# A change to a kernel

A Trainium2 kernel in raw Bass for eight cores. Each change is traced through the code before it is run; then its result is given, and at the end why.

## The inputs

The reference program's inputs, by name, type and shape, before any split over the cores:

~~~text
x: float32 [8, 64, 512]
ctx_1024: float32 [8, 1024, 256]
L0_xattn_Wq: float32 [512, 2048]
L0_xattn_Wk: float32 [256, 2048]
L0_xattn_Wv: float32 [256, 2048]
L0_xattn_Wo: float32 [2048, 512]
L0_xattn_gq: float32 [128]
L0_xattn_gk: float32 [128]
L0_attn_W_in: float32 [512, 512]
L0_attn_W_gate: float32 [2048, 512]
L0_attn_b_gate: float32 [2048]
L0_attn_rms_w: float32 [128]
L0_attn_W_out: float32 [512, 512]
L0_ffn_attn_norm_w: float32 [512]
L0_ffn_q_w: float32 [2048, 512]
L0_ffn_k_w: float32 [512, 512]
L0_ffn_v_w: float32 [512, 512]
L0_ffn_o_w: float32 [512, 2048]
L0_ffn_q_norm_w: float32 [128]
L0_ffn_k_norm_w: float32 [128]
L0_ffn_ffn_norm_w: float32 [512]
L0_ffn_gate_w: float32 [8, 512]
L0_ffn_wg: float32 [8, 352, 512]
L0_ffn_wu: float32 [8, 352, 512]
L0_ffn_wd: float32 [8, 512, 352]
L1_xattn_Wq: float32 [512, 512]
L1_xattn_bq: float32 [512]
L1_xattn_Wk: float32 [256, 512]
L1_xattn_bk: float32 [512]
L1_xattn_Wv: float32 [256, 512]
L1_xattn_bv: float32 [512]
L1_xattn_Wkv_dca: float32 [256, 1024]
L1_xattn_bkv_dca: float32 [1024]
L1_xattn_qn_w: float32 [32]
L1_xattn_qn_b: float32 [32]
L1_xattn_kn_w: float32 [32]
L1_xattn_kn_b: float32 [32]
L1_xattn_kn_dca_w: float32 [32]
L1_xattn_kn_dca_b: float32 [32]
L1_xattn_Wo: float32 [512, 512]
L1_xattn_bo: float32 [512]
L1_attn_wq: float32 [512, 512]
L1_attn_bq: float32 [512]
L1_attn_wk: float32 [512, 512]
L1_attn_bk: float32 [512]
L1_attn_wv: float32 [512, 512]
L1_attn_bv: float32 [512]
L1_attn_wo: float32 [512, 512]
L1_attn_bo: float32 [512]
L1_ffn_ln_w: float32 [512]
L1_ffn_ln_b: float32 [512]
L1_ffn_W1: float32 [2048, 512]
L1_ffn_b1: float32 [2048]
L1_ffn_W2: float32 [512, 2048]
L1_ffn_b2: float32 [512]
~~~

## The kernel

This version passes the check below. Parts that the changes do not touch are left out, as marked.

~~~python
from contextlib import ExitStack
import concourse.bass as bass
import numpy as np
from concourse import mybir
F32 = mybir.dt.float32
F32R = mybir.dt.float32r
BF16 = mybir.dt.bfloat16
I32 = mybir.dt.int32
ALU = mybir.AluOpType
ACT = mybir.ActivationFunctionType
AX = mybir.AxisListType
CORES = 8
P = 128
T, D = 64, 512
FC = D // P
KEYS, C = 1024, 256
KT, CC = KEYS // P, C // P
H = 16
PAIRS = H // 2
HD0, HD1 = 128, 32
N0, N1 = H * HD0, H * HD1
NG = N0 // 512
RING = 4
QUARTERS = 4
HG = 512 // HD0
DCA = 16
G = 4
NH = 4
E, I = 8, 352
IH = I // 2
IC, IR = 4, I // 4
SLOTS, EARLY = 5, 3
DH = D // 2
LOWEST = -3.0e38
THIRD_ORDER = 3.0 / 8.0
MXB = 32
ROUNDER = 1.5 * 2.0 ** 23
PARTS, PART = 8, 4 * D
PART_SLOTS = 3
HF = 4 * D // 2
EARLY_VALUES = 2
HC = H // 4
(B_ATT0, B_CELL, B_CAUSAL, B_EXPERTS, B_ATT1, B_LINEAR, B_MX) = range(7)
class Steps:
    def __init__(self, sem):
        self.sem, self.n = sem, 0
    def link(self, eng, ins):
        self.n += 1
        ins.then_inc(self.sem, 1)
        eng.wait_ge(self.sem, self.n)
class Kit:
    def __init__(self, nc, dram):
        self.nc, self.dram = nc, dram
        self.buf, self.loaded = {}, {}
        self.sems, self.used, self.spent = [], set(), []
        self.dve = Steps(nc.alloc_semaphore("dve_step"))
    def sem(self, name):
        self.sems.append(self.nc.alloc_semaphore(name))
        return self.sems[-1]
    def close(self):
        self.spent = self.sems + [self.loaded.pop(name) for name in sorted(self.used)]
        self.sems, self.used = [], set()
    def clear_spent(self):
        self.nc.clear_and_free_semaphores(self.spent)
        self.spent = []
    def ps(self, name, shape, ctx, dt=F32):
        return ctx.enter_context(self.nc.psum_tensor("ps_" + name, shape, dt))
    def load(self, sp, name, src=None, dst=None, as_name=None):
        key = as_name or name
        self.loaded[key] = self.nc.alloc_semaphore("loaded_" + key)
        sp.dma_start(self.buf[name][:] if dst is None else dst,
                     self.dram[name] if src is None else src).then_inc(self.loaded[key], 16)
    def arrived(self, eng, *names):
        for name in names:
            self.used.add(name)
            eng.wait_ge(self.loaded[name], 16)
def place(k, ctx, buffers):
    nc = k.nc
    base, top = -(-nc.sbuf_base // 64) * 64, nc.sbuf_top
    ctx.enter_context(nc.sbuf_tensor("sb_all", [P, (top - base) // 4 - 16], F32))
    size_of = {F32: 4, F32R: 4, BF16: 2}
    sizes = {b[0]: -(-int(np.prod(b[1][1:])) * size_of[b[2]] // 64) * 64 for b in buffers}
    def addresses(order):
        placed, at_of = [], {}
        for name, _, _, first, last in sorted(buffers, key=order):
            at = base
            for low, high in sorted((low, high) for low, high, f, l in placed if f <= last and first <= l):
                if at + sizes[name] <= low:
                    break
                at = max(at, high)
            placed.append((at, at + sizes[name], first, last))
            at_of[name] = at
        return max(high for _, high, _, _ in placed), at_of
# ... lines 94 to 237 left out
def shared_rooms(k):
# ... lines 239 to 267 left out
    b["l0a_w_in"], b["l0a_w_out"] = [b["l0x_fold_room"][:, i * 2048:(i + 1) * 2048].rearrange("p (f n) -> p f n", f=FC) for i in range(2)]
def wait(eng, sem, value):
    if value > 0:
        eng.wait_ge(sem, value)
def rsqrt(k, dve, y, v, t):
    nv, link = k.nc.vector, k.dve.link
    column = len(v.shape) == 2 and v.shape[1] == 1
    def weigh():
        if column:
            link(dve, nv.tensor_scalar(t, y, v, y, ALU.mult, ALU.mult))
        else:
            link(dve, nv.tensor_tensor(t, y, y, ALU.mult))
            link(dve, nv.tensor_tensor(t, t, v, ALU.mult))
# ... lines 281 to 289 left out
    nv, link = k.nc.vector, k.dve.link
# ... lines 291 to 304 left out
    nv, link = k.nc.vector, k.dve.link
    small = k.buf["ln_small"]
    parts, stats, v, t, inverse, both = small[:, 0:6], small[:, 6:8], small[:, 8:9], small[:, 9:10], small[:, 10:11], small[:, 11:12]
# ... lines 308 to 317 left out
def products(pe, out, pairs):
    for n, (lhsT, rhs) in enumerate(pairs):
        last = pe.matmul(out, lhsT, rhs, start=(n == 0), stop=(n == len(pairs) - 1))
    return last
def split_pairs(a, b):
    return [(a[0], b[0]), (a[0], b[1]), (a[1], b[0])]
def keep_warm(k, pe, bank, n):
    ident = k.buf["ident"][:]
    for _ in range(n):
        pe.matmul(bank[:, 0:2 * P], ident, ident.unsqueeze(1).to_broadcast([P, 2, P]), start=True, stop=True)
def tokens_to_features(k, pe, out, xn):
    for f in range(FC):
        last = pe.transpose(out[:, f * T:(f + 1) * T], xn[:, f * P:(f + 1) * P], k.buf["ident"][0:T, 0:T])
    return last
def packed(pe, out, x, weight, n, first, width):
    for c in range(n):
        for half in range(2):
            part = weight[c] if isinstance(weight, list) else weight[:, c]
            last = pe.matmul(out[half * T:(half + 1) * T, :], x[:, c, :], part[:, first[half]:first[half] + width],
                             start=(c == 0), stop=(c == n - 1))
    return last
def output_rows(pe, bank, x, weight, n):
    return packed(pe, bank[:, 0:DH], x, weight, n, (0, DH), DH)
def add_rows(nv, x, bank):
    for half in range(2):
        last = nv.tensor_tensor(x[:, half * DH:(half + 1) * DH], x[:, half * DH:(half + 1) * DH], bank[half * T:(half + 1) * T, 0:DH], ALU.add)
    return last
def turn(k, pe, out, rows, n):
    for i in range(n):
        last = pe.transpose(out[:, i * P:(i + 1) * P], rows[:, i * P:(i + 1) * P], k.buf["ident"][:])
    return last
def halves_first(t):
    return t.rearrange("p (a j) t -> p j a t", a=2)
def flat(bank):
    return bank[:, 0:FC * T].rearrange("p (f n) -> p f n", f=FC)
def attend0_block(k):
    nc, b = k.nc, k.buf
    with ExitStack() as ctx:
# ... lines 356 to 360 left out
        S = lambda what: k.sem("att0_" + what)
# ... lines 362 to 367 left out
        scores_done, scaled, maxed, top_turned, top_ready, top_read, spread = (
            S("scores_done"), S("scaled"), S("maxed"), S("top_turned"), S("top_ready"), S("top_read"), S("spread"))
# ... lines 370 to 372 left out
        z, zmax, top, rk = b["att0_z"], b["att0_zmax"], b["att0_top"], b["rk0"]
# ... lines 374 to 377 left out
        def keys_of(part, c, t):
            return part[:, t // 2, c, (t % 2) * P:(t % 2 + 1) * P]
        def slot(half, t):
            return ps[:, 4 + t % 4, :] if half == 0 else ps[:, t % 2, :]
        with nc.Block() as block:
            @block.sync
            def _(sp):
                def load_ctx(q):
                    k.load(sp, "ctxT", k.dram["ctxT_parts"][q], b["ctxT"][:, q], f"ctxT_quarter{q}")
                def load_weights(g):
                    k.load(sp, "l0x_wk", k.dram["l0x_wk"][g], b["l0x_wk"][:, g], f"l0x_wk{g}")
                def load(*names):
                    for name in names:
                        k.load(sp, name, dst=b[name])
# ... lines 392 to 413 left out
            def _(pool):
# ... lines 415 to 424 left out
                for half in range(2):
                    for t in range(1, KT):
                        pool.wait_ge(exp_done, half * KT + t + 1)
                        wait(pool, added, half * (KT - 1) + t - 1)
                        before = z[:, half, 0, :] if t == 1 else zmax[:, half, :]
                        ng.tensor_tensor(zmax[:, half, :], before, z[:, half, t, :], ALU.add).then_inc(added, 1)
            @block.tensor
            def _(pe):
                def key_norms(n):
                    g, t = divmod(n, KT)
                    if t == 0:
                        pe.wait_ge(weights_split, g + 1)
                    if g == 0 and t % 2 == 0:
                        pe.wait_ge(ctx_split, t // 2 + 1)
                    wait(pe, squared, n - RING + 1)
                    pairs = []
                    for c in range(CC):
                        pairs += split_pairs([keys_of(x, c, t) for x in (th, tl)], [x[:, g % 2, c, :] for x in (wh, wl)])
                    products(pe, ps[:, n % RING, :], pairs).then_inc(keys_done, 1)
                def scores(half, t):
                    if half == 0:
                        wait(pe, scaled, t - 3)
                    else:
                        wait(pe, scaled, KT + t - 1 if t > 1 else 0)
                    pairs = []
                    for c in range(CC):
                        pairs += split_pairs([keys_of(x, c, t) for x in (th, tl)], [x[:, half, c, :] for x in (b["rows0_hi"], b["rows0_lo"])])
                    products(pe, slot(half, t), pairs).then_inc(scores_done, 1)
                def turn_max(half):
                    pe.wait_ge(maxed, (half + 1) * (KT - 1))
                    wait(pe, top_read, half)
                    turn(k, pe, ps_top, zmax[:, half, :], 4).then_inc(top_turned, 1)
                def spread_max(half):
                    pe.wait_ge(top_ready, half + 1)
                    for i in range(4):
                        last = pe.matmul(ps_max[half][:, i * P:(i + 1) * P], top[:, half, i:i + 1].to_broadcast([P, P]), b["ident"][:], start=True, stop=True)
                    last.then_inc(spread, 1)
                def weigh(half, t):
                    pe.wait_ge(exp_done, half * KT + t + 1)
                    for c in range(CC):
                        last = pe.matmul(out_banks[half][:, c, :], b["ctxK"][:, t, c * P:(c + 1) * P], z[:, half, t, :], start=(t == 0), stop=(t == KT - 1))
                    if t == KT - 1:
                        last.then_inc(means_done, 1)
                def add_up(half):
                    pe.wait_ge(added, (half + 1) * (KT - 1))
                    wait(pe, sums_read, half)
                    for i in range(4):
                        last = pe.matmul(ps_sum[:, 4 * half + i:4 * half + i + 1], zmax[:, half, i * P:(i + 1) * P], b["ones"][:], start=True, stop=True)
                    last.then_inc(sums_done, 1)
                for n in range(units):
# ... lines 475 to 489 left out
                    if n == 20:
                        k.arrived(pe, "l0x_wkT")
                        for half in range(2):
                            pe.wait_ge(qT_ready, 2 if half else 1)
                            for c in range(CC):
                                for i in range(8):
# ... lines 496 to 522 left out
            def _(act):
                activation = nc.scalar.activation
                def high_ctx(q):
                    k.arrived(act, f"ctxT_quarter{q}")
                    activation(th[:, q], b["ctxT"][:, q], ACT.Identity).then_inc(ctx_high, 1)
                def high_w(g):
                    k.arrived(act, f"l0x_wk{g}")
                    wait(act, keys_done, KT * (g - 1))
                    activation(wh[:, g % 2], b["l0x_wk"][:, g], ACT.Identity).then_inc(weights_high, 1)
                high_ctx(0)
# ... lines 533 to 536 left out
                for n in range(units):
                    act.wait_ge(keys_done, n + 1)
                    wait(act, summed, n - RING + 1)
                    activation(b["kn_squares"][:, n % RING, :], ps[:, n % RING, :], ACT.Square).then_inc(squared, 1)
                    if n in (KT, 2 * KT):
# ... lines 542 to 558 left out
                def exponentials(half, t):
                    act.wait_ge(lowered, half * KT + t + 1)
                    activation(z[:, half, t, :], z[:, half, t, :], ACT.Exp).then_inc(exp_done, 1)
# ... lines 562 to 571 left out
            def _(dve):
                nv, link = nc.vector, k.dve.link
                def low_ctx(q):
                    dve.wait_ge(ctx_high, q + 1)
                    nv.tensor_tensor(tl[:, q], b["ctxT"][:, q], th[:, q].bitcast(F32), ALU.subtract).then_inc(ctx_split, 1)
                def add_squares(n):
                    g, t = divmod(n, KT)
                    dve.wait_ge(squared, n + 1)
                    nv.tensor_reduce(b["kn_ss"][:, t, HG * g:HG * (g + 1)],
                                     b["kn_squares"][:, n % RING, :].rearrange("p (h d) -> p h d", d=HD0), AX.X, ALU.add).then_inc(summed, 1)
                def key_roots(g):
                    dve.wait_ge(summed, KT * (g + 1))
                    v, y, tmp = [x[:, :, HG * g:HG * (g + 1)] for x in (b["kn_ss"], rk, b["kn_root"])]
                    link(dve, nv.tensor_scalar(v, v, 1.0 / HD0, 1e-5, ALU.mult, ALU.add))
                    rsqrt(k, dve, y, v, tmp)
                def scale_scores(half, t):
                    dve.wait_ge(scores_done, half * KT + t + 1)
                    nv.tensor_tensor(in_heads(z[:, half, t, :]), in_heads(slot(half, t)),
                                     rk[:, t, 8 * half:8 * half + 8].unsqueeze(2).to_broadcast([P, 8, T]), ALU.mult).then_inc(scaled, 1)
                    if t:
                        dve.wait_ge(scaled, half * KT + t + 1)
                        wait(dve, maxed, half * (KT - 1) + t - 1)
                        before = z[:, half, 0, :] if t == 1 else zmax[:, half, :]
                        nv.tensor_tensor(zmax[:, half, :], before, z[:, half, t, :], ALU.max).then_inc(maxed, 1)
                def read_top(half):
                    dve.wait_ge(top_turned, half + 1)
                    nv.tensor_reduce(top[:, half, :], ps_top.rearrange("p (i n) -> p i n", i=4), AX.X, ALU.max).then_inc(top_ready, 1)
                    dve.wait_ge(top_ready, half + 1)
                    dve.sem_inc(top_read, 1)
                def lower(half, t):
                    if t == 0:
                        dve.wait_ge(spread, half + 1)
                    nv.tensor_tensor(z[:, half, t, :], z[:, half, t, :], ps_max[half], ALU.subtract).then_inc(lowered, 1)
                def shares(half):
                    dve.wait_ge(sums_done, half + 1)
                    link(dve, nv.reciprocal(share[:, 4 * half:4 * half + 4], ps_sum[:, 4 * half:4 * half + 4]))
                    dve.sem_inc(sums_read, 1)
# ... lines 609 to 656 left out
def cell_block(k):
    nc, b = k.nc, k.buf
    with ExitStack() as ctx:
# ... lines 660 to 665 left out
        S = lambda what: k.sem("cell_" + what)
# ... lines 667 to 676 left out
            def _(sp):
                for name in ("l1x_wk", "l1x_bk", "l0f_aux", "l0f_gate_w"):
                    k.load(sp, name)
                for i in range(2):
                    k.load(sp, "l0f_wqk", k.dram["l0f_wqk"][:, 2 * i:2 * i + 2, :],
                           b[f"wqk_room{i}"][:].rearrange("p (f n) -> p f n", f=2), f"l0f_wqk{i}")
                k.load(sp, "l0f_wv", dst=b["l0f_wv"])
                for name in ("l1x_ctx_dca", "l1x_wdk", "l1x_bk_dca", "l1x_norm_vecs"):
                    k.load(sp, name)
                sp.wait_ge(out_done, 1)
                k.load(sp, "l0f_wo", dst=b["l0f_wo"])
                load_expert(k, sp, 0)
            @block.gpsimd
            def _(pool):
                k.clear_spent()
# ... lines 692 to 811 left out
def load_expert(k, sp, e):
    slot = e % SLOTS
    k.load(sp, "l0f_up", k.dram["l0f_up"][e], k.buf[f"l0f_up{slot}"][:], f"up{e}")
    k.load(sp, "l0f_down", k.dram["l0f_down"][e], k.buf[f"l0f_down{slot}"][:], f"down{e}")
def load_part(k, sp, i):
    k.load(sp, "l1f_part", k.dram["l1f_w"][i], k.buf[f"l1f_part{i % PART_SLOTS}"][:], f"part{i}")
def exponents(k, dve, i):
    nv, link = k.nc.vector, k.dve.link
    top, inverse = [k.buf[f"l1f_{what}{i % 2}"] for what in ("part_top", "part_inverse")]
    raw = k.buf[f"l1f_part{i % PART_SLOTS}"]
    k.arrived(dve, f"part{i}")
    link(dve, nv.tensor_reduce(top[:], in_blocks(raw[:]), AX.X, ALU.max, apply_absolute_value=True))
    link(dve, nv.tensor_scalar(top[:], top[:], 2.0 ** -120, None, ALU.max))
    link(dve, nv.tensor_scalar(top[:].bitcast(I32), top[:].bitcast(I32), 0x7F800000, None, ALU.bitwise_and))
    return nv.tensor_scalar(inverse[:].bitcast(I32), top[:].bitcast(I32), -1.0, float(260 << 23), ALU.mult, ALU.add)
def block_scale(k, i, out):
    return k.nc.vector.tensor_scalar(out, k.buf[f"l1f_part_top{i % 2}"][:], -2.0 ** -6, None, ALU.mult)
class PartSteps:
    def __init__(self, k):
        self.rounders_ready, self.exps_ready, self.scaled, self.shifted, self.rounded = (
            k.sem("part_" + what) for what in ("rounders_ready", "exps_ready", "scaled", "shifted", "rounded"))
def part_of(k, i):
    return k.buf[f"l1f_part{i % PART_SLOTS}"][:]
def scale_part(k, pool, steps, i):
    pool.wait_ge(steps.exps_ready, i + 1)
    inverse = k.buf[f"l1f_part_inverse{i % 2}"][:].unsqueeze(2).to_broadcast([P, PART // MXB, MXB])
    k.nc.gpsimd.tensor_tensor(in_blocks(part_of(k, i)), in_blocks(part_of(k, i)), inverse, ALU.mult).then_inc(steps.scaled, 1)
def round_part(k, act, steps, i):
    raw, rounders = part_of(k, i), k.buf["l1f_rounders"]
    act.wait_ge(steps.rounders_ready, 2)
    act.wait_ge(steps.scaled, i + 1)
    k.nc.scalar.activation(raw, raw, ACT.Identity, bias=rounders[:, 0:1]).then_inc(steps.shifted, 1)
    act.wait_ge(steps.shifted, i + 1)
    k.nc.scalar.activation(raw, raw, ACT.Relu, bias=rounders[:, 1:2], scale=-1.0).then_inc(steps.rounded, 1)
def causal_block(k, steps):
    nc, b = k.nc, k.buf
    A = H + G
    R = A // 2
    with ExitStack() as ctx:
# ... lines 851 to 854 left out
        S = lambda what: k.sem("l0f_" + what)
# ... lines 856 to 878 left out
        with nc.Block() as block:
            @block.sync
            def _(sp):
                for e in range(1, EARLY):
                    load_expert(k, sp, e)
                for i in range(2):
                    load_part(k, sp, i)
                sp.wait_ge(qk_done, 3)
                for e in range(EARLY, SLOTS):
                    load_expert(k, sp, e)
                sp.wait_ge(v_done, 1)
                load_part(k, sp, 2)
            @block.gpsimd
            def _(pool):
                ng = nc.gpsimd
                swap, mask, before = b["l0f_swap"], b["l0f_mask"], b["l0f_before"]
                k.clear_spent()
                ng.memset(apart[:], 0.0).then_inc(apart_zeroed, 1)
                ng.memset(swap[:], 0.0).then_inc(zeroed, 1)
                ng.memset(mask[:], 0.0).then_inc(zeroed, 1)
                ng.memset(before[:], 1.0).then_inc(zeroed, 1)
                pool.wait_ge(zeroed, 3)
                for n, base in enumerate((64, -64)):
# ... lines 902 to 904 left out
                for n, half in enumerate((mask[0:T, :], mask[T:, :])):
                    ng.affine_select(out=half, in_=half, compare_op=ALU.is_ge, fill=LOWEST, base=0,
                                     pattern=[[-1, T]], channel_multiplier=1).then_inc(const_ready, 1)
                    pool.wait_ge(const_ready, n + 3)
                ng.affine_select(out=before[:], in_=before[:], compare_op=ALU.is_ge, fill=0.0, base=-1,
                                 pattern=[[1, E], [-1, E]], channel_multiplier=0).then_inc(const_ready, 1)
                for n, (first, last) in enumerate(parts):
# ... lines 912 to 1060 left out
def quantise(k, dve, x, out, y, small):
    nv, link = k.nc.vector, k.dve.link
    p, n = x.shape[0], x.shape[1]
    top, inverse = small[0:p, 0, 0:n], small[0:p, 1, 0:n]
    over = lambda v: v.unsqueeze(2).to_broadcast([p, n, MXB])
    link(dve, nv.tensor_reduce(top, x, AX.X, ALU.max, apply_absolute_value=True))
    link(dve, nv.tensor_scalar(top, top, 2.0 ** -120, None, ALU.max))
    link(dve, nv.tensor_scalar(top.bitcast(I32), top.bitcast(I32), 0x7F800000, None, ALU.bitwise_and))
    link(dve, nv.tensor_scalar(inverse.bitcast(I32), top.bitcast(I32), -1.0, float(260 << 23), ALU.mult, ALU.add))
# ... lines 1070 to 1073 left out
def in_blocks(v):
    return v.rearrange("p (n m) -> p n m", m=MXB)
def experts_block(k, steps):
    nc, b = k.nc, k.buf
    with ExitStack() as ctx:
# ... lines 1079 to 1084 left out
        S = lambda what: k.sem("moe_" + what)
# ... lines 1086 to 1100 left out
        with nc.Block() as block:
            @block.sync
            def _(sp):
                def part(i):
                    wait(sp, part_done, i - PART_SLOTS + 1)
                    load_part(k, sp, i)
                k.load(sp, "ctxT1", k.dram["ctxT"])
# ... lines 1108 to 1119 left out
            def _(pool):
                k.clear_spent()
                for i in range(2, PARTS):
                    scale_part(k, pool, steps, i)
                pool.wait_ge(rk_ready, 1)
                for t in range(0, KT // 2, 2):
                    normalise_keys(k, t).then_inc(keys_normed, 1)
            @block.tensor
            def _(pe):
                def up(e):
                    k.arrived(pe, f"up{e}")
                    wait(pe, inner_ready, e - 1)
                    packed(pe, ps_u[:, e % 2, 0:I], b["l0f_h2T"], up_cols(e), FC, (0, I), I).then_inc(up_done, 1)
                def turn_inner(e):
                    pe.wait_ge(inner_ready, e + 1)
                    wait(pe, innerT_ready, e)
                    for j in range(2):
                        last = pe.transpose(ps_i[0:IR, e % 2, j * P:(j + 1) * P], inner[:, e % 2, j * IR:(j + 1) * IR], b["ident"][:])
                    last.then_inc(inner_turned, 1)
                def down(e):
                    k.arrived(pe, f"down{e}")
                    pe.wait_ge(innerT_ready, e + 1)
                    for c in range(IC):
                        for half in range(2):
                            last = pe.matmul(ps_d[half * T:(half + 1) * T, 0:DH], innerT[:, e % 2, c % 2, (c // 2) * T:(c // 2 + 1) * T],
                                             down_rows(e)[:, c, half * DH:(half + 1) * DH], start=(e == 0 and c == 0), stop=(e == E - 1 and c == IC - 1))
                    last.then_inc(down_done, 1)
                def turn_part(i):
                    pe.wait_ge(part_done, i + 1)
                    wait(pe, stored, i)
                    for r in range(4):
                        for c in range(4):
                            dst = ps_w[:, c, r, :] if i < 4 else ps_w[:, r, c, :]
                            last = pe.transpose(dst, quant[i % 2][:, (4 * r + c) * P:(4 * r + c + 1) * P], ident16[:])
                    last.then_inc(turned, 1)
                def keys(t):
                    if t == 0:
                        k.arrived(pe, "ctxT1")
                        pe.wait_ge(route_shifted, 1)
                    wait(pe, keys_stored, t)
                    products(pe, ps_l[:], [(b["ctxT1"][:, c, t * P:(t + 1) * P], b["l1x_wk"][:, c, :]) for c in range(CC)]).then_inc(keys_done, 1)
                k.arrived(pe, "l0f_gate_w")
# ... lines 1162 to 1179 left out
            def _(act):
                activation = nc.scalar.activation
                def store_part(i):
                    act.wait_ge(turned, i + 1)
                    if i < 4:
                        dst, src = w1T[:, :, i * D:(i + 1) * D], ps_w[:].rearrange("p c r n -> p c (r n)")
                    else:
                        dst, src = w2T[:, :, (i - 4) * P:(i - 3) * P], ps_w[:].rearrange("p r c n -> p (r c) n")
                    activation(dst, src, ACT.Identity).then_inc(stored, 1)
                activation(ident16[:], b["ident"][:], ACT.Identity).then_inc(ident_copied, 1)
                def square_keys(t):
                    act.wait_ge(keys_stored, t + 1)
                    wait(act, keys_summed, t)
                    activation(b["l1x_squares"][:], b["l1x_keys"][:, t, :], ACT.Square).then_inc(keys_squared, 1)
                def up_tanh(e):
                    act.wait_ge(up_done, e + 1)
                    wait(act, inner_turned, e - 1)
                    activation(inner[:, e % 2], ps_u[:, e % 2, 0:IH], ACT.Tanh, scale=0.5).then_inc(tanh_done, 1)
                act.wait_ge(route_shifted, 1)
                activation(b["l0f_route"][:, 0], b["l0f_route"][:, 0], ACT.Exp).then_inc(route_exp, 1)
                up_tanh(0)
                for e in range(E):
                    if e + 1 < E:
                        up_tanh(e + 1)
                    act.wait_ge(inner_turned, e + 1)
                    wait(act, down_done, e - 1)
                    activation(innerT[:, e % 2], ps_i[0:IR, e % 2, 0:2 * P].rearrange("p (j n) -> p j n", j=2), ACT.Identity).then_inc(innerT_ready, 1)
                    if e:
# ... lines 1208 to 1219 left out
            def _(dve):
                nv, link = nc.vector, k.dve.link
                def finish(i):
                    dve.wait_ge(steps.rounded, i + 1)
                    wait(dve, scale_ready, i - 1)
                    wait(dve, turned, i - 1)
                    nv.scalar_tensor_tensor(in_blocks(quant[i % 2][:]), in_blocks(part_of(k, i)), -127.0, over(scales[i % 2]), ALU.add, ALU.mult).then_inc(part_done, 1)
                for i in range(2):
# ... lines 1228 to 1251 left out
                def store_keys(t):
                    dve.wait_ge(keys_done, t + 1)
                    nv.tensor_tensor(b["l1x_keys"][:, t, :], ps_l[:], b["l1x_bk"][:], ALU.add).then_inc(keys_stored, 1)
                def sum_keys(t):
                    dve.wait_ge(keys_squared, t + 1)
                    sum_squares(k, t).then_inc(keys_summed, 1)
# ... lines 1258 to 1282 left out
def value_rows(k, pe, out, t):
    return products(pe, out, [(k.buf["ctxT1"][:, c, t * P:(t + 1) * P], k.buf["l1x_wv"][:, c, :]) for c in range(CC)])
def sum_squares(k, t):
    return k.nc.vector.tensor_reduce(k.buf["l1x_ss"][:, t, :], k.buf["l1x_squares"][:].rearrange("p (h d) -> p h d", d=HD1), AX.X, ALU.add)
def key_scales(k, dve, tiles, scratch):
    ss, rk = k.buf["l1x_ss"], k.buf["l1x_rk"]
    k.dve.link(dve, k.nc.vector.tensor_scalar(ss[:, tiles], ss[:, tiles], 1.0 / HD1, 1e-6, ALU.mult, ALU.add))
    rsqrt(k, dve, rk[:, tiles], ss[:, tiles], scratch[:, tiles])
def normalise_keys(k, t):
    view = k.buf["l1x_keys"][:, t:t + 2, :].rearrange("p t (h d) -> p (t h) d", d=HD1)
    scale = k.buf["l1x_rk"][:, t:t + 2, :].rearrange("p t h -> p (t h)").unsqueeze(2).to_broadcast([P, 2 * H, HD1])
    return k.nc.gpsimd.tensor_tensor(view, view, scale, ALU.mult)
def centre_heads(k, dve, x, tmp, small, eps):
    nv, link = k.nc.vector, k.dve.link
    p, n, d = x.shape
    mean, var = [small[0:p, i, 0:n] for i in range(2)]
    link(dve, nv.tensor_reduce(mean, x, AX.X, ALU.add))
    link(dve, nv.tensor_scalar(mean, mean, 1.0 / d, None, ALU.mult))
    link(dve, nv.tensor_tensor(x, x, mean.unsqueeze(2).to_broadcast([p, n, d]), ALU.subtract))
    link(dve, nv.tensor_tensor(tmp, x, x, ALU.mult))
    link(dve, nv.tensor_reduce(var, tmp, AX.X, ALU.add))
    link(dve, nv.tensor_scalar(var, var, 1.0 / d, eps, ALU.mult, ALU.add))
def scale_heads(k, dve, x, small):
    p, n, d = x.shape
    var, y, t = [small[0:p, i, 0:n] for i in range(1, 4)]
    rsqrt(k, dve, y, var, t)
    k.dve.link(dve, k.nc.vector.tensor_tensor(x, x, y.unsqueeze(2).to_broadcast([p, n, d]), ALU.mult))
def attend1_block(k):
    nc, b = k.nc, k.buf
    with ExitStack() as ctx:
# ... lines 1313 to 1321 left out
        S = lambda what: k.sem("l1x_" + what)
# ... lines 1323 to 1327 left out
        dca_scores, dca_shifted, dca_exp, dca_prob, pT_done, pT_ready, d_done, own_ready = (
            S("dca_scores"), S("dca_shifted"), S("dca_exp"), S("dca_prob"), S("dca_pT_done"), S("dca_pT_ready"), S("d_done"), S("own_ready"))
        scores_done, copied, maxed, top_turned, top_read, top_ready, spread = (
            S("scores_done"), S("copied"), S("maxed"), S("top_turned"), S("top_read"), S("top_ready"), S("spread"))
        lowered, exp_done, values_done, added, sums_done = S("lowered"), S("exp_done"), S("values_done"), S("added"), S("sums_done")
        q, a, tmp, small, apart, prob = b["l1x_q"], b["l1x_a"], b["l1x_tmp"], b["l1x_small"], b["l1x_keys_apart"], b["l1x_prob"]
        keys, keyT, values, rows, z, zmax = b["l1x_keys"], b["l1x_keyT"], b["l1x_values"], b["l1x_rows_apart"], b["l1x_z"], b["l1x_zmax"]
        top, total, share = b["l1x_top"], b["l1x_zmax"], b["l1x_share"]
        own, heads = b["l1x_own_heads"], b["l1x_heads"]
        qn_w, qn_b, kn_w = [b["l1x_norm_vecs"][:, i, :].unsqueeze(1).to_broadcast([P, PAIRS, HD1]) for i in range(3)]
        order = list(range(1, KT)) + [0]
        first_late = KT // 2
        cut = lambda t: slice(t * P, (t + 1) * P)
        in_heads = lambda v: v.rearrange("p (c j n) -> p c j n", c=2, j=4)
        turned = lambda bank: bank[:, 0:DH].rearrange("p (j a t) -> p j a t", j=2, a=2)
        def rows_part(j):
            part = slice(HD1 * j, HD1 * (j + 1))
            return halves_first(rows[part, :, j, :]), turned(ps_a[part])
        def slot(half, i):
            banks = score_banks[half]
            return ps[:, banks[i % len(banks)], :]
        with nc.Block() as block:
            @block.sync
            def _(sp):
                for name in ("l1x_bo", "l1x_wo", "l1a_vecs", "l1a_own", "l1a_bo", "l1a_wk", "l1a_wv"):
                    k.load(sp, name)
            @block.gpsimd
            def _(pool):
# ... lines 1356 to 1361 left out
                pool.wait_ge(rk_ready, 1)
                pool.wait_ge(q_ready, 1)
                for t in range(KT // 2, KT, 2):
                    normalise_keys(k, t).then_inc(normed, 1)
                for half, many in enumerate((KT, first_late)):
                    for i in range(1, many):
                        pool.wait_ge(exp_done, half * KT + i + 1)
                        wait(pool, added, half * (KT - 1) + i - 1)
                        first = z[:, half, order[0], :] if i == 1 else total[:, half, :]
                        ng.tensor_tensor(total[:, half, :], first, z[:, half, order[i], :], ALU.add).then_inc(added, 1)
            @block.tensor
            def _(pe):
                def values_of(n):
                    if n > 2:
                        pe.wait_ge(v_stored, n)
                    value_rows(k, pe, ps[:, value_banks[n], :], EARLY_VALUES + n).then_inc(v_done, 1)
                def turn_keys(i):
                    t = order[i]
                    if t >= KT // 2:
                        pe.wait_ge(normed, (t - KT // 2) // 2 + 1)
                    wait(pe, keyT_ready, i - 1)
                    turn(k, pe, ps[:, 4 + i % 2, :], keys[:, t, :], HC).then_inc(keyT_done, 1)
                def scores(half, i):
                    t, n = order[i], half * KT + i
                    if half == 0:
                        pe.wait_ge(keyT_ready, i + 1)
                        wait(pe, copied, i - 1)
                    else:
                        wait(pe, copied, KT - 1 + i if i < 2 else KT + i - 2)
                    for c in range(2):
                        last = pe.matmul(slot(half, i)[:, c * 256:(c + 1) * 256], keyT[:, 2 * half + c, cut(t)],
                                         rows[:, 2 * half + c].rearrange("p j n -> p (j n)"), start=True, stop=True)
                    last.then_inc(scores_done, 1)
                def turn_max(half):
                    pe.wait_ge(maxed, (half + 1) * (KT - 1))
                    wait(pe, top_read, half)
                    turn(k, pe, ps_top, zmax[:, half, :], 4).then_inc(top_turned, 1)
                def spread_max(half):
                    pe.wait_ge(top_ready, half + 1)
                    for i in range(4):
                        last = pe.matmul(ps_max[half][:, cut(i)], top[:, half, i:i + 1].to_broadcast([P, P]), b["ident"][:], start=True, stop=True)
                    last.then_inc(spread, 1)
                def weigh(half, i):
                    t = order[i]
                    pe.wait_ge(exp_done, half * KT + i + 1)
                    for c in range(2):
                        for j in range(4):
                            h = 8 * half + 4 * c + j
                            last = pe.matmul(out_banks[half][HD1 * j:HD1 * (j + 1), c, 0:T], values[:, t, h * HD1:(h + 1) * HD1],
                                             in_heads(z[:, half, t, :])[:, c, j], start=(i == 0), stop=(i == KT - 1), tile_position=(0, HD1 * j))
                    if i == KT - 1:
                        last.then_inc(values_done, 1)
                def add_up(half, part, first, final):
                    for c in range(2):
                        for j in range(4):
                            last = pe.matmul(sum_cols[half][HD1 * j:HD1 * (j + 1), c, :], b["ones"][:].to_broadcast([P, HD1]),
                                             in_heads(part)[:, c, j], start=first, stop=final, tile_position=(0, HD1 * j))
                    if final:
                        last.then_inc(sums_done, 1)
# ... lines 1421 to 1446 left out
                        last.then_inc(dca_scores, 1)
                    if i < 3:
                        values_of(3 + i)
                    if i == 4:
                        pe.wait_ge(dv_ready, 1)
                        pe.wait_ge(dca_prob, 1)
                        for side in range(2):
                            last = pe.transpose(ps_dca[:, side * T:(side + 1) * T], prob[:, 8 * side:8 * side + 8, :].rearrange("p h n -> p (h n)"),
                                                b["ident"][0:T, 0:T])
                        last.then_inc(pT_done, 1)
                    if i == 6:
                        pe.wait_ge(pT_ready, 1)
                        pe.wait_ge(v_stored, KT - EARLY_VALUES)
                        for hc in range(HC):
                            last = pe.matmul(ps_d[:, hc * T:(hc + 1) * T], b["l1x_dca_values"][:, hc * P:(hc + 1) * P], b["l1x_dca_pT"][:, hc // 2, :],
                                             start=True, stop=True)
                        last.then_inc(d_done, 1)
                scores(1, 0)
                turn_max(0)
                scores(1, 1)
                spread_max(0)
                pe.wait_ge(own_ready, 1)
                for i in range(2, KT):
                    scores(1, i)
                    weigh(0, i - 2)
                turn_max(1)
                weigh(0, KT - 2)
                weigh(0, KT - 1)
                spread_max(1)
                for i in range(KT):
                    weigh(1, i)
                    if i >= first_late:
                        add_up(1, z[:, 1, order[i], :], i == first_late, False)
                    if i == 5:
                        pe.wait_ge(added, KT - 1)
                        add_up(0, total[:, 0, :], True, True)
                pe.wait_ge(added, KT - 1 + first_late - 1)
                add_up(1, total[:, 1, :], False, True)
            @block.scalar
            def _(act):
                activation = nc.scalar.activation
                def store_values(n):
                    act.wait_ge(v_done, n + 1)
                    activation(values[:, EARLY_VALUES + n, :], ps[:, value_banks[n], :], ACT.Identity).then_inc(v_stored, 1)
                def store_keys(i):
                    act.wait_ge(keyT_done, i + 1)
                    activation(keyT[:, :, cut(order[i])], ps[:, 4 + i % 2, :].rearrange("p (c n) -> p c n", c=HC), ACT.Identity).then_inc(keyT_ready, 1)
                def copy_scores(half, i):
                    act.wait_ge(scores_done, half * KT + i + 1)
                    bias = mask[:, 0:1] if order[i] == 0 else 0.0
                    activation(z[:, half, order[i], :], slot(half, i), ACT.Identity, bias=bias).then_inc(copied, 1)
                def exponentials(half, i):
                    act.wait_ge(lowered, half * KT + i + 1)
                    activation(z[:, half, order[i], :], z[:, half, order[i], :], ACT.Exp, scale=HD1 ** -0.5).then_inc(exp_done, 1)
                act.wait_ge(xT_done, 1)
                activation(b["xT"][:], flat(ps_x), ACT.Identity).then_inc(xT_ready, 1)
# ... lines 1503 to 1517 left out
                        store_keys(i + 2)
                    if i < 3:
                        store_values(3 + i)
                    if i == 2:
                        act.wait_ge(dca_shifted, 1)
                        activation(prob[:], prob[:], ACT.Exp, scale=HD1 ** -0.5).then_inc(dca_exp, 1)
                    if i == 5:
                        act.wait_ge(pT_done, 1)
                        activation(b["l1x_dca_pT"][:], ps_dca[:, 0:2 * T].rearrange("p (a n) -> p a n", a=2), ACT.Identity).then_inc(pT_ready, 1)
                for i in range(KT):
                    if i > 1:
                        exponentials(0, i - 2)
                    copy_scores(1, i)
                for i in range(KT - 2, KT):
                    exponentials(0, i)
                for i in range(KT):
                    exponentials(1, i)
            @block.vector
            def _(dve):
                nv, link = nc.vector, k.dve.link
                by_head = lambda t: t.rearrange("p (h d) -> p h d", d=HD1)
                qh, ah, th = by_head(q[:]), by_head(a[:]), by_head(tmp[:])
                biases = b["l1x_v_biases"]
                def highest(half, i):
                    dve.wait_ge(copied, half * KT + i + 1)
                    wait(dve, maxed, half * (KT - 1) + i - 1)
                    before = z[:, half, order[0], :] if i == 1 else zmax[:, half, :]
                    nv.tensor_tensor(zmax[:, half, :], z[:, half, order[i], :], before, ALU.max).then_inc(maxed, 1)
                def read_top(half):
                    dve.wait_ge(top_turned, half + 1)
                    nv.tensor_reduce(top[:, half, :], ps_top.rearrange("p (i n) -> p i n", i=4), AX.X, ALU.max).then_inc(top_ready, 1)
                    dve.wait_ge(top_ready, half + 1)
                    dve.sem_inc(top_read, 1)
                def lower(half, i):
                    if i == 0:
                        dve.wait_ge(spread, half + 1)
                    nv.tensor_tensor(z[:, half, order[i], :], z[:, half, order[i], :], ps_max[half], ALU.subtract).then_inc(lowered, 1)
                def join(half):
                    dve.wait_ge(values_done, half + 1)
                    dve.wait_ge(sums_done, half + 1)
                    mine = heads[:, 2 * half:2 * half + 2, :]
                    link(dve, nv.reciprocal(share[:, half], sum_cols[half]))
                    link(dve, nv.tensor_tensor(mine, out_banks[half][:, :, 0:T], share[:, half], ALU.mult))
                    nv.tensor_tensor(mine, mine, own[:, 2 * half:2 * half + 2, :], ALU.add)
                link(dve, sum_squares(k, KT - 1))
                key_scales(k, dve, slice(KT // 2, KT), b["l1x_rk_late"])
                dve.sem_inc(rk_ready, 1)
                k.arrived(dve, "l1x_own", "l1x_v_biases", "l1x_bq")
                dve.wait_ge(q_done, 1)
                link(dve, nv.tensor_tensor(q[:], ps_q[:, 0:DH], b["l1x_bq"][:], ALU.add))
                centre_heads(k, dve, qh, th, small, 1e-6)
                scale_heads(k, dve, qh, small)
                link(dve, nv.tensor_tensor(qh, qh, qn_w, ALU.mult))
                nv.tensor_tensor(qh, qh, qn_b, ALU.add).then_inc(q_ready, 1)
                dve.wait_ge(q_ready, 1)
                nv.tensor_tensor(ah, qh, kn_w, ALU.mult).then_inc(a_ready, 1)
                dve.wait_ge(zeroed, 1)
                dve.wait_ge(aT_done, 1)
                for j in range(2, 4):
                    last = nv.tensor_copy(*rows_part(j))
                last.then_inc(rows_ready, 1)
                dve.wait_ge(dv_done, 1)
                nv.tensor_tensor(by_head(b["l1x_dca_values"][:]), by_head(ps_dca), b["l1x_own"][:].unsqueeze(2).to_broadcast([P, H, HD1]),
                                 ALU.mult).then_inc(dv_ready, 1)
                nv.tensor_tensor(biases[:, 0, :], biases[:, 0, :], biases[:, 1, :], ALU.add)
                over = lambda v: v.unsqueeze(2).to_broadcast([T, H, DCA])
                sc = ps_q[0:T, 0:H * DCA].rearrange("p (h n) -> p h n", n=DCA)
                dve.wait_ge(dca_scores, 1)
                link(dve, nv.reduce_max(small[0:T, 1, :], sc, AX.X))
                nv.tensor_tensor(prob[:], sc, over(small[0:T, 1, :]), ALU.subtract).then_inc(dca_shifted, 1)
                for i in range(1, KT):
                    highest(0, i)
                    if i == 3:
                        dve.wait_ge(dca_exp, 1)
                        link(dve, nv.reduce_sum(small[0:T, 2, :], prob[:], AX.X))
                        link(dve, nv.reciprocal(small[0:T, 3, :], small[0:T, 2, :]))
                        nv.tensor_tensor(prob[:], prob[:], over(small[0:T, 3, :]), ALU.mult).then_inc(dca_prob, 1)
                dve.wait_ge(d_done, 1)
                nv.tensor_tensor(own[:], flat(ps_d), biases[:, 0, :].unsqueeze(2).to_broadcast([P, FC, T]), ALU.add).then_inc(own_ready, 1)
                read_top(0)
                highest(1, 1)
                for i in range(2, KT):
                    lower(0, i - 2)
                    highest(1, i)
                lower(0, KT - 2)
                lower(0, KT - 1)
                read_top(1)
                for i in range(KT):
                    lower(1, i)
                join(0)
                join(1)
def linear_block(k):
    nc, b = k.nc, k.buf
    VW = P + 4
    with ExitStack() as ctx:
        ps_o = k.ps("lin_o", [P, 512], ctx)
        ps_v = k.ps("lin_v", [P, 512], ctx)
        ps_d = k.ps("lin_d", [P, 512], ctx)
        ps_q = k.ps("lin_q", [P, 512], ctx)
        ps_x = k.ps("lin_x", [P, 512], ctx)
        ps_k = k.ps("lin_k", [P, 512], ctx)
        ps_kv = k.ps("lin_kv", [P, 2, 512], ctx)
        S = lambda what: k.sem("lin_" + what)
        out_done = S("out_done")
        xn_ready, xT_done, xT_ready = S("xn_ready"), S("xT_done"), S("xT_ready")
        k_done, v_done, q_done, k_biased, k_low, k_exp, keys_ready = S("k_done"), S("v_done"), S("q_done"), S("k_biased"), S("k_low"), S("k_exp"), S("keys_ready")
        ones_ready, values_ready, q_biased, q_low, q_exp, q_ready, qT_done, qT_ready = (
            S("ones_ready"), S("values_ready"), S("q_biased"), S("q_low"), S("q_exp"), S("q_ready"), S("qT_done"), S("qT_ready"))
        kv_done, kv_ready, qkv_done, attended = S("kv_done"), S("kv_ready"), S("qkv_done"), S("attended")
        heads, keys, keys_exp, values, kv, rows = b["l1x_heads"], b["l1a_keys"], b["l1a_keys_exp"], b["l1a_values"], b["l1a_kv"], b["l1a_rows"]
        queries, queries_exp, qT = b["l1a_queries"], b["l1a_queries_exp"], b["l1a_qT"]
        bq, bk, bv = [b["l1a_vecs"][:, i, :] for i in range(3)]
        with nc.Block() as block:
            @block.sync
            def _(sp):
                for name in ("l1a_wq", "l1a_wo", "l1f_vecs", "l1f_b1"):
                    k.load(sp, name)
            @block.gpsimd
            def _(pool):
                k.clear_spent()
                nc.gpsimd.memset(values[:, :, P:], 1.0).then_inc(ones_ready, 1)
# ... lines 1639 to 1686 left out
            def _(dve):
# ... lines 1688 to 1705 left out
                dve.wait_ge(k_exp, 1)
                nv.scalar_tensor_tensor(keys[:], keys[:], 0.0, keys_exp[:], ALU.max, ALU.add).then_inc(keys_ready, 1)
                dve.wait_ge(ones_ready, 1)
                dve.wait_ge(v_done, 1)
                in_chunks = lambda v: v.rearrange("p (c n) -> p c n", c=2)
                nv.tensor_tensor(values[:, :, 0:P], in_chunks(ps_v[:, 0:DH]), in_chunks(bv), ALU.add).then_inc(values_ready, 1)
                dve.wait_ge(q_exp, 1)
                nv.scalar_tensor_tensor(queries[:], queries[:], 0.0, queries_exp[:], ALU.max, ALU.add).then_inc(q_ready, 1)
                dve.wait_ge(kv_done, 1)
                nv.tensor_tensor(kv[:].rearrange("p (a c) n -> p a c n", a=2), ps_kv[:, :, 0:2 * VW].rearrange("p a (c n) -> p a c n", n=VW),
# ... lines 1716 to 1727 left out
def mx_block(k):
    nc, b = k.nc, k.buf
    with ExitStack() as ctx:
# ... lines 1731 to 1735 left out
        S = lambda what: k.sem("l1f_" + what)
# ... lines 1737 to 1746 left out
            def _(sp):
                sp.wait_ge(x_ready, 1)
                sp.dma_start(k.dram["out"], b["x"][:]).then_inc(x_stored, 16)
                sp.wait_ge(x_stored, 16)
# ... lines 1751 to 1840 left out
def chunks(w):
    n = w.shape[0] // P
    return np.ascontiguousarray(w.reshape(n, P, -1).transpose(1, 0, 2))
def along(v, rows=P):
    return np.ascontiguousarray(np.broadcast_to(v.reshape(1, -1), (rows, v.size)))
def parities(w, width):
    return np.ascontiguousarray(w.reshape(w.shape[0], -1, 2, width).transpose(0, 2, 1, 3)).reshape(w.shape)
def halves(v):
    return np.ascontiguousarray(np.repeat(v.reshape(2, -1), T, axis=0))
def turns():
    freqs = (np.float32(1.0) / np.float32(1000000.0) ** (np.arange(0, HD0, 2, dtype=np.float32) / np.float32(HD0))).astype(np.float32)
    angle = np.outer(np.arange(T, dtype=np.float32), freqs).astype(np.float32)
    return np.cos(angle).astype(np.float32), np.sin(angle).astype(np.float32)
def lay_out(a):
# ... lines 1855 to 1860 left out
    shared = {
# ... lines 1862 to 1874 left out
        "l0f_aux": np.concatenate([chunked("L0_ffn_attn_norm_w"), chunked("L0_ffn_ffn_norm_w"), g["L0_ffn_q_norm_w"].reshape(P, 1),
                                   g["L0_ffn_k_norm_w"].reshape(P, 1), np.tile(cos.T, (2, 1)), np.concatenate([-sin.T, sin.T])], 1),
# ... lines 1877 to 1918 left out
def kernel(**inputs):
    import concourse.bacc as bacc
    from concourse.bass_utils import run_bass_kernel_spmd as run
    shared, own = lay_out(inputs)
    nc = bacc.Bacc("TRN2", target_bir_lowering=False, num_devices=CORES)
    dram = {name: nc.dram_tensor("in_" + name, a.shape, mybir.dt.from_np(a.dtype), kind="ExternalInput").ap()
            for name, a in {**shared, **own[0]}.items()}
    dram["out"] = nc.dram_tensor("out_x", (T, D), F32, kind="ExternalOutput").ap()
    build(nc, dram)
    maps = [{"in_" + name: a for name, a in {**shared, **mine}.items()} for mine in own]
    results = run(nc, maps, core_ids=list(range(CORES))).results
    return np.stack([np.asarray(r["out_x"]).reshape(T, D) for r in results])
~~~

## The check

Each version is built for the chip and then run in the instruction-level simulator with its race detector on. The run must end, and the outputs must be finite and agree with the reference within bounds. A version can fail by a data race, a semaphore race, a deadlock, NaN or inf, wrong values, a read of memory that it has not written, or a refusal by the build. The simulator fills memory that was never written with NaN and refuses most reads of bytes that still belong to an earlier tile.

## Change 1, to the kernel above

~~~diff
--- before.py
+++ after.py
@@ -1386,8 +1386,10 @@
                     if half == 0:
                         pe.wait_ge(keyT_ready, i + 1)
                         wait(pe, copied, i - 1)
+                        wait(pe, maxed, i - 2)
                     else:
                         wait(pe, copied, KT - 1 + i if i < 2 else KT + i - 2)
+                        wait(pe, maxed, KT - 2 + i if i < 2 else KT + i - 4)
                     for c in range(2):
                         last = pe.matmul(slot(half, i)[:, c * 256:(c + 1) * 256], keyT[:, 2 * half + c, cut(t)],
                                          rows[:, 2 * half + c].rearrange("p j n -> p (j n)"), start=True, stop=True)
@@ -1471,8 +1473,8 @@
                     weigh(0, i - 2)
                 turn_max(1)
                 weigh(0, KT - 2)
+                spread_max(1)
                 weigh(0, KT - 1)
-                spread_max(1)
                 for i in range(KT):
                     weigh(1, i)
                     if i >= first_late:
@@ -1542,7 +1544,8 @@
                     dve.wait_ge(copied, half * KT + i + 1)
                     wait(dve, maxed, half * (KT - 1) + i - 1)
                     before = z[:, half, order[0], :] if i == 1 else zmax[:, half, :]
-                    nv.tensor_tensor(zmax[:, half, :], z[:, half, order[i], :], before, ALU.max).then_inc(maxed, 1)
+                    fresh = slot(half, i) if order[i] else z[:, half, 0, :]
+                    nv.tensor_tensor(zmax[:, half, :], fresh, before, ALU.max).then_inc(maxed, 1)
                 def read_top(half):
                     dve.wait_ge(top_turned, half + 1)
                     nv.tensor_reduce(top[:, half, :], ps_top.rearrange("p (i n) -> p i n", i=4), AX.X, ALU.max).then_inc(top_ready, 1)
@@ -1595,12 +1598,12 @@
                 dve.wait_ge(d_done, 1)
                 nv.tensor_tensor(own[:], flat(ps_d), biases[:, 0, :].unsqueeze(2).to_broadcast([P, FC, T]), ALU.add).then_inc(own_ready, 1)
                 read_top(0)
-                highest(1, 1)
-                for i in range(2, KT):
-                    lower(0, i - 2)
+                lower(0, 0)
+                lower(0, 1)
+                for i in range(1, KT):
                     highest(1, i)
-                lower(0, KT - 2)
-                lower(0, KT - 1)
+                    if i + 1 < KT:
+                        lower(0, i + 1)
                 read_top(1)
                 for i in range(KT):
                     lower(1, i)
~~~

### Trace

1. The diff, hunk by hunk.
 - `scores` in the tensor queue: adds `wait(pe, maxed, i - 2)` for half 0, and `KT - 2 + i` (i < 2) or `KT + i - 4` for half 1. It touches semaphore `maxed` and the score banks.
 - The tensor queue tail: `spread_max(1)` moves ahead of `weigh(0, KT - 1)`. It touches `ps_max[1]` and `top_ready`.
 - `highest`: the fresh operand becomes `slot(half, i)` in PSUM instead of `z[:, half, order[i], :]`, except where `order[i]` is 0.
 - Vector queue, half 1: `lower(0, 0)` and `lower(0, 1)` come first, then each `highest(1, i)` is followed by `lower(0, i + 1)`.

2. Numbers for `maxed`. `highest(half, i)` runs for i = 1..7 and is the only writer of `maxed`, so after `highest(0, i)` it is i and after `highest(1, i)` it is 7 + i. `order` is [1,2,3,4,5,6,7,0], so slots are read by the Vector engine for i = 1..6 only. At i = 7 `fresh` is `z[:, half, 0, :]`, which carries the mask bias. Slot 0 of each half is never read by the Vector engine, since `before` at i = 1 comes from z.

3. Bank reuse, half 0. `score_banks` is in the left-out lines. The passing wait `wait(pe, copied, i - 1)` lets scores(0, i) start when copies 0..i-2 are finished, which fits a reuse distance of two or more. Is the Vector read of slot i-2 finished too? The new wait asks `maxed >= i - 2`, exactly `highest(0, i-2)`. First trips: i = 2 asks 0, and slot 0 has no Vector reader. i = 3 asks 1, which is `highest(0, 1)`; i = 7 asks 5. Each reader is covered.

4. Bank reuse, half 1. The passing waits `copied` 7, 8, then `KT + i - 2` leave copies through (1, i-3) finished, so the reuse distance is at least three. The new values are:
 - i = 0: 6, `highest(0, 6)`, the last half-0 slot read.
 - i = 1: 7, all of half 0.
 - i = 2: 6, and `turn_max(0)` ahead of it on this queue has already waited for 7.
 - i = 3: 7, where slot (1, 0) has no Vector reader.
 - i = 4: 8, `highest(1, 1)`.
 - i = 7: 11, `highest(1, 4)`.

 At distance three every earlier reader is included.

5. Can the Scalar and Vector engines now read one bank together? The Trainium skill's PSUM page makes read against read a collision too. `highest` first does `dve.wait_ge(copied, half * KT + i + 1)`, so the Scalar copy of that slot has completed. A later copy in that bank needs a later `scores` there, which waits for `maxed`. The matrix write is held by the same wait. No overlap remains within the score slots.

6. Is the operand legal? `fresh` is PSUM and `before` is SBUF (z or zmax), so there is only one PSUM input, as the VectorE rule requires. The slot has 512 columns, matching zmax; `copy_scores` already copies the same slot shape into z. The copy used Identity with bias 0.0 for these i, so the maximum is of the same numbers, given the hidden dtype of z holds fp32. At worst the subtracted maximum would differ by rounding, and it cancels in the normalisation.

7. Deadlock in half 0? Before `highest(0, 1)` the Vector queue waits for `dv_done` and `dca_scores`, and scores(0, 3) now waits for `highest(0, 1)`. Is `dca_scores` raised by the matrix queue only after scores(0, 3)? The line `last.then_inc(dca_scores, 1)` is printed, but its condition is in the left-out lines. The Scalar queue at its trip i = 2 waits for `dca_shifted`, which needs `dca_scores`. That bounds it early, but strictly only before keys stored in later trips are needed. A trip of 2 or less is consistent with that; the printed lines show no cycle, though this place stays the least visible.

8. The rest of half 0. At matrix trip 4, `dca_prob` is waited for. The Vector queue makes it after `highest(0, 3)`, which needs `copied` 4, and after `dca_exp`, which the Scalar queue issues at i = 2. Scores 0..3 have been issued by then. scores(0, 5) wants `maxed` 3 and scores(0, 6) wants 4; `highest(0, 4)` needs only `copied` 5 and the probability work before it. No request points forward.

9. Deadlock in half 1, queue by queue. Matrix: scores(1,0), turn_max(0), scores(1,1), spread_max(0), then scores(1,i) and weigh(0,i-2). Scalar: copy 0, copy 1, exp 0, copy 2, exp 1, copy 3, exp 2, and so on. Vector: read_top(0), lower 0, lower 1, highest 1, lower 2, highest 2.
 - weigh(0,0) needs exp 0, hence lower 0, hence `spread` 1, issued earlier by the matrix queue.
 - weigh(0,1) needs lower 1 and copy(1,2), and scores(1,2) is already issued.
 - scores(1,4) needs `copied` 10 and `maxed` 8; `highest(1,1)` needs `copied` 10, both slots ready.
 - weigh(0,2) needs lower 2, after highest 1, and exp 2, after copy(1,3); both are available.
 - scores(1,7) needs `highest(1,4)`, which needs `copied` 13, copy(1,4).
 - weigh(0,5) needs lower 5, after that same highest, and exp 5, after copy(1,6).

 The tail: `highest(1,7)` needs copy(1,7), which follows exp 5, already fed by lower 5. Then `turn_max(1)` gets `maxed` 14. The chain drains.

10. `spread_max(1)` ahead of `weigh(0, 7)`. If `ps_max[1]` shares storage with `ps_max[0]`, formerly `exp_done` 8 implied that lower(0, 7) had read it. Does anything still imply this? `spread_max(1)` waits for `top_ready` 2, set by `read_top(1)`, which stands after lower(0, 7) and highest(1, 7) on the Vector queue. The VectorE page says the next operation does not start until the pipe empties, with an exception for partition-start effects that lets it be read only as start order. Here `read_top(1)` also waits for `top_turned` 2, which follows `highest(1, 7)` completing through the matrix engine, two instructions after lower(0, 7) in a strict FIFO. The read is over by then.

11. Could `ps_max[1]` overlay a score slot or an open accumulation? `maxed` 14 closes all Vector slot reads, and each `highest` waited for its copy, so `copied` is 16. The half-0 sums in `out_banks[0]` are read at the end by `join(0)`, after `spread_max(1)` in both versions, so overlap there would already destroy them.

12. zmax is also `total`. The Pool writes `total[:, 0]` after `exp_done` 2, which lies behind `spread` 1 and so behind `turn_max(0)`. `total[:, 1]` is written after `exp_done` 10, behind `read_top(1)`. The reordered lowers do not touch `z[:, 1]`, which highest(1, 1) uses as `before`. Counts of `lowered` still run 1..8 in i order.

13. Weighing: every new slot read has a matching `maxed` wait, the half-1 interleaving drains, and the moved spread stays behind the last use. The remaining doubt is the unseen position of `dca_scores` in the half-0 loop, which would hang if it came after scores(0, 3). The riskiest new access is the Vector read of `slot(half, i)`, closed by `wait(pe, maxed, KT - 2 + i if i < 2 else KT + i - 4)` and its half-0 partner. The forecast is a pass.

Verdict before the run: it passes the check (chance of passing: 84 in 100).

### Result

The version passed the check. It also gave the right result on a Trainium2 chip.

## Why change 1 passed

A near version failed with a data race:

~~~text
PsumBankConflict: PSUM bank conflict (core 0): PE WRITE(ps_l1x) and the earlier DVE READ(ps_l1x) both use PSUM bank 1, partitions 0-31, and nothing orders them: the earlier instruction is DVE instruction #458 and engine PE is only synchronized with DVE instructions through #453.
Prior Instruction I-3548 : DVE TensorTensor wait:S[l1x_copied]>=2 out=[dt.float32@sb_l1x_zmax_156_set:[[1024, 128], [1, 512]]] in=[dt.float32@ps_l1x_set+512:[[4096, 128], [1, 512]], dt.float32@sb_l1x_z_155_set+512:[[8192, 128], [1, 512]]] op=AluOpType.max  update:S[l1x_maxed]++1
[cut]
~~~

From that version to this one:

~~~diff
--- before.py
+++ after.py
@@ -1387,6 +1387,8 @@
                         pe.wait_ge(keyT_ready, i + 1)
                         wait(pe, copied, i - 1)
+                        wait(pe, maxed, i - 2)
                     else:
                         wait(pe, copied, KT - 1 + i if i < 2 else KT + i - 2)
+                        wait(pe, maxed, KT - 2 + i if i < 2 else KT + i - 4)
                     for c in range(2):
                         last = pe.matmul(slot(half, i)[:, c * 256:(c + 1) * 256], keyT[:, 2 * half + c, cut(t)],
@@ -1472,6 +1474,6 @@
                 turn_max(1)
                 weigh(0, KT - 2)
+                spread_max(1)
                 weigh(0, KT - 1)
-                spread_max(1)
                 for i in range(KT):
                     weigh(1, i)
~~~

It holds because every later matrix write into a bank that the Vector engine now reads waits for that read. One exposed place is half 0. `wait(pe, copied, i - 1)` proves only that the Scalar copies are done, while `fresh` now reads `slot(half, i)` in PSUM afterwards. In the starting kernel `highest` read z, so `copied` was enough.

The near version lacks both `maxed` waits. Its message blames a Vector max that waits for `l1x_copied` >= 2 and reads `ps_l1x_set+512`: 512 fp32 is one 2 KiB bank, so this is `highest(0, 1)` on bank 1. The PE write is not named further. It is likely `scores(0, 3)`, whose `copied` wait of 2 does not cover that read, and PE was synchronised only through #453.

`wait(pe, maxed, i - 2)` asks for 1 at i = 3, which is exactly `highest(0, 1)`. In half 1 the added values 6, 7, then `KT + i - 4` reach `highest(1, 1)` at i = 4. The deciding rule comes from the message and the PSUM skill page: two engines on one bank and quadrant must be ordered.

The trace in hindsight. The forecast was right. Steps 3 and 4 decided it: at i = 3 the wait is 1, and half 1 gives 6, 7, 6, 7, 8 and 11 at i = 7, all of which recount.

Step 10 is loose in one clause: "does not start until the pipe empties, with an exception for partition-start effects". The skill page does say this, but adds that an instruction that is not held starts earlier; it is mainly a differing start quadrant that holds one, so the partition starts are not the exception but what makes the rule apply. Its count is loose as well: in the new order `highest(1, 7)` is the very next Vector instruction after lower(0, 7), and only the reduction of `read_top(1)` is two after it. The step's conclusion rests on the `maxed` 14 and `top_turned` chain.

The left-out lines carried step 7 (place of `dca_scores`), step 8's issue order and the reuse distances in steps 3 and 4. The pass settles that no deadlock arises there. The message prints z as `dt.float32`, closing step 6's doubt.

To carry over. When a Vector read moves from an SBUF copy to the PSUM bank itself, check that the next matrix write into that bank is ordered after this reader, for instance by a wait for this reader's own semaphore at the count of the exact read or a later one, and not only after the copying engine's read.
